# A change to a kernel

A Trainium2 kernel in raw Bass. Each change is traced through the code before it is run; then its result is given, and at the end why.

## The inputs

From the reference program:

~~~python
kernel_name = 'mk_gps_d2_gnn_r8_21a7ee'
~~~

The reference program's inputs, by name, type and shape:

~~~text
x: float32 [1250, 512]
src: int32 [20000]
dst: int32 [20000]
edge_attr_8: float32 [20000, 8]
L0_gnn_ln_g: float32 [512]
L0_gnn_ln_b: float32 [512]
L0_gnn_Wq: float32 [512, 512]
L0_gnn_bq: float32 [512]
L0_gnn_Wk: float32 [512, 512]
L0_gnn_bk: float32 [512]
L0_gnn_Wv: float32 [512, 512]
L0_gnn_bv: float32 [512]
L0_gnn_W1: float32 [512, 512]
L0_gnn_b1: float32 [512]
L0_gnn_W2: float32 [512, 512]
L0_gnn_b2: float32 [512]
L0_mix_Wqkv: float32 [1536, 512]
L0_mix_Wout: float32 [512, 512]
L0_mix_bout: float32 [512]
L0_ffn_Wg: float32 [512, 8]
L0_ffn_bg: float32 [8]
L0_ffn_W1: float32 [8, 512, 256]
L0_ffn_b1: float32 [8, 256]
L0_ffn_W2: float32 [8, 256, 512]
L0_ffn_b2: float32 [8, 512]
L1_gnn_W1l: float32 [512, 512]
L1_gnn_b1l: float32 [512]
L1_gnn_W1r: float32 [512, 512]
L1_gnn_W2l: float32 [512, 512]
L1_gnn_b2l: float32 [512]
L1_gnn_W2r: float32 [512, 512]
L1_gnn_ln1_w: float32 [512]
L1_gnn_ln1_b: float32 [512]
L1_gnn_ln2_w: float32 [512]
L1_gnn_ln2_b: float32 [512]
L1_mix_Wq: float32 [512, 512]
L1_mix_Wk: float32 [512, 512]
L1_mix_Wv: float32 [512, 512]
L1_mix_Wo: float32 [512, 512]
L1_mix_bo: float32 [512]
L1_mix_proj: float32 [266, 64]
L1_ffn_Wg: float32 [512, 16]
L1_ffn_bg: float32 [16]
L1_ffn_We: float32 [16, 512, 512]
L1_ffn_be: float32 [16, 512]
~~~

## The kernel

This version passes the check below. Parts that the changes do not touch are left out, as marked.

~~~python
from collections import namedtuple
from contextlib import ExitStack
import concourse.bass as bass
from concourse import mybir
import numpy as np
P = 128
N = 1250
D = 512
E = 20000
H = 8
HD = D // H
NT = 10
NP = NT * P
LAST = N - (NT - 1) * P
KC = D // P
# ... lines 16 to 19 left out
ST = 176
# ... lines 21 to 62 left out
    return c, np.broadcast_to(np.arange(NP, dtype=np.float16), (P, NP)).copy()
class Build:
    def __init__(self, nc, a, out):
        self.nc, self.a, self.out, self.stage = nc, a, out, 0
        self.where = {}
    def over(self, name, new, shape, dt=F32, words=0):
        return self.nc.alloc_sbuf_tensor_at(f"s{self.stage}_{new}", shape, dt, offset=self.where[name] + 4 * words)
    def tools(self, ctx, sems):
        nc = self.nc
        self.stage = n = self.stage + 1
        def sb(name, shape, dt=F32):
            self.where[name] = -(-nc.sbuf_base // 32) * 32
            return ctx.enter_context(nc.sbuf_tensor(f"s{n}_{name}", shape, dt))
        ps = lambda name, shape, dt=F32: ctx.enter_context(nc.psum_tensor(f"s{n}_{name}", shape, dt))
        self.held = held = []
        ctx.callback(self.clear, held)
        s = namedtuple("Semaphores", sems)(*[self.semaphore(f"{n}_{self.stage}") for n in sems.split()])
        return sb, ps, s
# ... lines 81 to 84 left out
    def semaphore(self, name):
        self.held.append(self.nc.alloc_semaphore(name))
        return self.held[-1]
def chain(eng, sem):
    n = [0]
    def link(ins):
        n[0] += 1
        ins.then_inc(sem, 1)
        eng.wait_ge(sem, n[0])
# ... lines 94 to 131 left out
class Norm:
# ... lines 133 to 153 left out
    def apply(self, out, rows, t):
        return self.nc.scalar.activation(out[:, t, :], rows[:, t, :], ACT.Identity, scale=self.ln[:, 1, t:t + 1],
                                         bias=self.ln[:, 2, t:t + 1])
# ... lines 157 to 176 left out
        return self.nc.scalar.activation(out, rows, ACT.Identity, scale=self.ln[:, n % 4, 2:3], bias=self.ln[:, n % 4, 3:4])
def row_chunks(w):
    return w.rearrange("(c p) n -> p c n", p=P)
def bcast(v, parts=P):
    return v.rearrange("(a n) -> a n", a=1).broadcast_to([parts, v.shape[0]])
def prepare(b, top):
# ... lines 183 to 208 left out
    with ExitStack() as ctx:
        sb, ps, s = b.tools(ctx, "cst_in iota_in x_in ids_in ew_in gb_in zeroed stats roots root2 scaled xn tp tp_free onehot "
                                "chain_v counted offs_ps based pairs mm mm_free ids rec_ready pad_ready zero_in "
                                "pad_out kv_sb consts lnb")
        w_in = [b.semaphore(f"w_in{i}") for i in range(2)]
# ... lines 214 to 228 left out
        bias = sb("bias", [P, 2, D])
# ... lines 230 to 233 left out
        before = sb("before", [EP, EP], BF16)
# ... lines 235 to 298 left out
        def _(act):
# ... lines 300 to 319 left out
            for t in range(NT):
                nc.scalar.activation(xn[:, t, :], b.R0[:, t, :], ACT.Identity, scale=ln[:, 1, t:t + 1],
                                     bias=ln[:, 2, t:t + 1]).then_inc(s.xn, 1)
# ... lines 323 to 330 left out
        def _(dve):
            link = chain(dve, s.chain_v)
            v = nc.vector
            v.memset(b.R0[96:P, NT - 1, :], 0.0).then_inc(s.zeroed, 1)
# ... lines 335 to 346 left out
            v.tensor_copy(identb[:, :], ident).then_inc(s.consts, 1)
# ... lines 348 to 379 left out
            v.tensor_tensor(base[1], by_tile, base[0], ALU.subtract).then_inc(s.based, 1)
# ... lines 381 to 387 left out
            def place(g):
                t0 = 12 * g
                nt = sum(k for _, k in GROUPS[g])
                for t, k in GROUPS[g]:
# ... lines 392 to 397 left out
                    v.tensor_tensor(pick[:, 0:k, EP:WB].rearrange("p t (i l) -> p t i l", i=2),
                                    src[:, :, EP:WB].rearrange("p t (i l) -> p t i l", i=2),
                                    oh[:EP, t:t + k, HI:].unsqueeze(2).broadcast_to([EP, k, 2, LO]), ALU.mult).then_inc(s.mm_free, 1)
# ... lines 401 to 408 left out
            def project(i, t):
# ... lines 410 to 412 left out
                if t < 0:
                    dve.wait_ge(w_in[i], 32)
                    v.tensor_tensor(bias[:, i, :], src[:, :], bias[:, i, :], ALU.add).then_inc(s.mm_free, 1)
# ... lines 416 to 420 left out
                v.scalar_tensor_tensor(out=kvs[:, j % 4, :], in0=src[:, :], scalar=b.rs[:, t:t + 1],
                                       in1=bias[:, i, :], op0=ALU.mult, op1=ALU.add).then_inc(s.kv_sb, 1)
# ... lines 423 to 431 left out
            v.tensor_copy(lnb[:, :, :], b.cols[:, KC:2 * KC].unsqueeze(2).broadcast_to([P, KC, P])).then_inc(s.lnb, 1)
# ... lines 433 to 442 left out
        def _(pe):
# ... lines 444 to 462 left out
            pe.wait_ge(s.consts, 1)
# ... lines 464 to 508 left out
def linear_attention(b, top):
    nc, a, cst = b.nc, b.a, b.cst
    ident = cst[:, 0:128]
    with ExitStack() as ctx:
        sb, ps, s = b.tools(ctx, "fa fa_free fd fd_free kmax kexp qsub qexp qn v_in krow qT_in ctx_in cv ca "
                                "dst_oh dst_ps dst_sb deg_out deg_in degmax q_in")
        w_in = [b.semaphore(f"mw_in{i}") for i in range(3)]
# ... lines 516 to 544 left out
        def _(sp):
            for i in (1, 0, 2):
                sp.dma_start(w[i][:, :, :], row_chunks(a["L0_mix_WqkvT"])[:, :, i * D:(i + 1) * D]).then_inc(w_in[i], 16)
# ... lines 548 to 567 left out
        def _(pe):
# ... lines 569 to 583 left out
            def rows(dst, wi, t, sem):
# ... lines 585 to 674 left out
        def _(dve):
# ... lines 676 to 704 left out
            for t in range(NT):
                dve.wait_ge(s.fd, t + 1)
                link(nc.vector.tensor_reduce(hm[:, t, 0, :], heads(bank[4 + t % 4][:, :]), AX.X, ALU.max))
                nc.vector.tensor_tensor(heads(q[:, t, :]), heads(bank[4 + t % 4][:, :]), each(hm[:, t, 0, :]),
                                        ALU.subtract).then_inc(s.qsub, 1)
# ... lines 710 to 736 left out
def edge_scores(b, top):
# ... lines 738 to 741 left out
    b.vals = psb("vals", [P, NT, D])
    b.den = psb("den", [P, NT, 3 * H])
    b.fold = top.enter_context(ExitStack())
    psb, _, _ = b.tools(b.fold, "")
    b.w12 = psb("w12", [P, KC, D])
    b.b12 = psb("b12", [P, D])
# ... lines 748 to 750 left out
    b.W = psb("W", [P, ST, H])
    b.identb = psb("identb", [P, P], BF16)
    b.w12_in = b.semaphore("w12_in")
    b.w1T, b.w2 = b.over("AT", "w1T", [P, KC, D], F32, KC * NP), b.over("AT", "w2", [P, KC, D], F32, KC * (NP + D))
    with ExitStack() as ctx:
        sb, ps, s = b.tools(ctx, "loaded loaded1 qh ql identb zeroed ids idsT dist away ohT qe prod red wv_in vs vs_free v_sb")
        KB = 8
        arrived = [b.semaphore(f"k_in{i}") for i in range(KB)]
# ... lines 759 to 764 left out
        kbuf = [sb(f"kbuf{i}", [P, D]) if i % 2 else b.over("vals", f"kbuf{i}", [P, D], F32, i // 2 * D) for i in range(KB)]
        v_out = [b.semaphore(f"v_out{i}") for i in range(2)]
# ... lines 767 to 770 left out
        V_FROM, V_EVERY = 12, 3
# ... lines 772 to 774 left out
        recs, W, cst = b.recs, b.W, b.cst
# ... lines 776 to 779 left out
        def _(sp):
            by_lane = b.rec_dram.rearrange("(p t) w -> p t w", p=P)
            sp.dma_start(recs[:, 0:KB, :], by_lane[:, 0:KB, :]).then_inc(s.loaded, 16)
            sp.dma_start(recs[:, KB:ST, :], by_lane[:, KB:ST, :]).then_inc(s.loaded1, 16)
            sp.dma_start(wv[:, :, :], row_chunks(a["L0_gnn_Wv"])).then_inc(s.wv_in, 16)
            sp.dma_start(bv[:, :], bcast(a["L0_gnn_bv"])).then_inc(s.wv_in, 16)
            sp.wait_ge(s.ql, NT)
            sp.dma_start(b.w2[:, :, :], row_chunks(a["L0_gnn_W2"])).then_inc(b.w12_in, 16)
# ... lines 788 to 791 left out
            sp.dma_start(b.w1T[:, :, :], row_chunks(a["L0_gnn_W1T"])).then_inc(b.w12_in, 16)
# ... lines 793 to 806 left out
        def _(act):
            def one_hots(v):
                w = P * len(quad(v))
                act.wait_ge(s.dist, v + 1)
                nc.scalar.activation(away[v % 2][:, 0:w], psD[v % 2][:, 0:w], ACT.Square, bias=cst[:, 603:604], scale=-1.0).then_inc(s.away, 1)
# ... lines 812 to 814 left out
                nc.scalar.activation(ohT[v % 2][:, 0:w], away[v % 2][:, 0:w], ACT.Relu, bias=cst[:, 129:130], scale=-1.0).then_inc(s.ohT, 1)
            for j in range(NT):
                nc.scalar.activation(qh[:, j, :], q_rows[:, j, :], ACT.Copy).then_inc(s.qh, 1)
            act.wait_ge(s.zeroed, 1)
# ... lines 819 to 824 left out
        def _(dve):
            nc.vector.tensor_copy(b.identb[:, :], cst[:, 0:128]).then_inc(s.identb, 1)
            nc.vector.memset(idsT[1][:, :], 0.0).then_inc(s.zeroed, 1)
            nc.vector.memset(W[:, TILES:ST, :], 0.0)
            for j in range(NT):
                dve.wait_ge(s.qh, j + 1)
                nc.vector.tensor_tensor(ql[:, j, :], q_rows[:, j, :], qh[:, j, :], ALU.subtract).then_inc(s.ql, 1)
# ... lines 832 to 849 left out
            for t in range(TILES):
                k, rest = divmod(t - V_FROM - V_EVERY * KC, V_EVERY * KC)
# ... lines 852 to 903 left out
def edge_softmax(b, top):
# ... lines 905 to 910 left out
    b.v_arrived = [b.semaphore(f"v_in{i}") for i in range(VB)]
    with ExitStack() as ctx:
        sb, ps, s = b.tools(ctx, "c srep_s tpw tps evac ends sel selc carried squared minus back spread tb fin less fw fw_free row1")
# ... lines 914 to 928 left out
        b1 = sb("b1", [P, KC, P])
        bank = [ps(f"sb{i}", [P, D]) for i in range(8)]
        W, recs = b.W, b.recs
# ... lines 932 to 941 left out
        def _(dve):
            link = chain(dve, s.c)
            v = nc.vector
            v.tensor_copy(srep[:, :, :, :], recs[:, 0:ST, 3].rearrange("p (t g) -> p g t", t=16).unsqueeze(2).broadcast_to([P, G, H, 16])).then_inc(s.srep_s, 1)
# ... lines 946 to 989 left out
            def subtract(n):
                g0, g1 = third(n)
                dve.wait_ge(s.fin, n + 1)
                v.tensor_tensor(by_group(g0, g1), Wg[:, g0:g1, :, :].rearrange("p g h t -> p t (g h)"),
                                bank[3 + n][:, 0:(g1 - g0) * P].rearrange("p (x t) -> p t x", t=16), ALU.subtract).then_inc(s.less, 1)
# ... lines 995 to 1001 left out
        def _(pool):
            nc.gpsimd.tensor_copy(b1[:, :, :], b.cols[:, 8:8 + KC].unsqueeze(2).broadcast_to([P, KC, P])).then_inc(s.row1, 1)
# ... lines 1004 to 1042 left out
        def _(act):
# ... lines 1044 to 1056 left out
            for q, e in ((0, 0), (1, P - 1)):
                for g in range(G):
                    last = nc.scalar.activation(M[q][:, g, :], Ft[:, g, :], ACT.Square, bias=Ft[:, g, e:e + 1], scale=-1.0)
# ... lines 1060 to 1062 left out
                folded(b.w12[:, q, :])
            folded(b.w12[:, 2, :])
# ... lines 1065 to 1068 left out
            folded(b.w12[:, 3, :])
            folded(b.b12[:, :])
            act.wait_ge(s.tpw, 3)
def gather_values(b, t):
    k = t % len(b.vbuf)
# ... lines 1074 to 1100 stand in the diff
                sp.wait_ge(s.stored, 16 * (j + 1))
        @block.gpsimd
        def _(pool):
            for t in range(VB, TILES):
                pool.wait_ge(made[t % 2], (t - VB) // 2 + 1)
                gather_values(b, t)
        @block.vector
        def _(dve):
# ... lines 1109 to 1119 stand in the diff
                i, u = t % 2, t // 2
                if t % PART == 0:
                    split(t // PART)
                if t >= 2:
                    dve.wait_ge(s.used, t - 1)
                nc.vector.tensor_scalar(ohd[i][:, :], b.iota_h[:, :], recs[:, t, 1:2], None, ALU.is_equal)
                nc.vector.tensor_scalar(ohf[i][:, :], b.cst[:, 128:256], recs[:, t, 0:1], None, ALU.is_equal).then_inc(oh_s[i], 1)
                dve.wait_ge(arrived[t % VB], 16 * (t // VB + 1))
# ... lines 1128 to 1133 stand in the diff
                i, u = t % 2, t // 2
                into = lambda k, w: acc[:, bass.ds(g & 1, 1), k, 0:w].rearrange("p s w -> p (s w)") if t else acc[:, 0, k, 0:w]
                pe.wait_ge(s.ready, g + 1)
                pe.wait_ge(oh_s[i], u + 1)
# ... lines 1138 to 1144 stand in the diff
        def _(act):
            def clear(j):
                for k, w in enumerate(WIDE):
                    last = nc.scalar.activation(acc[:, j % 2, k, 0:w], zeros[:, 0:w], ACT.Copy)
                last.then_inc(s.ready, 1)
            act.wait_ge(s.zeroed, 1)
# ... lines 1151 to 1156 stand in the diff
                else:
                    act.wait_ge(s.used, TILES)
                if j >= 2:
                    act.wait_ge(s.stored, 16 * (j - 1))
                    act.wait_ge(s.rounded, j - 1)
                pV, pA = acc[:, j % 2, 3, :], acc[:, j % 2, :, :]
                for out, src in ((b.vals[:, j, :], pV), (b.den[:, j, :], pA[:, 2, 256:256 + 3 * H])):
                    nc.scalar.activation(out, src, ACT.Copy).then_inc(s.kept, 1)
                for k, (c0, cw) in enumerate(CH):
                    nc.scalar.activation(A32[j % 2][:, c0:c0 + cw], pA[:, k, 0:cw], ACT.Copy).then_inc(s.counts, 1)
                if j + 2 < NT:
                    act.wait_ge(s.kept, 2 * (j + 1))
                    act.wait_ge(s.counts, 3 * (j + 1))
                    clear(j + 2)
                act.wait_ge(s.counts, 3 * (j + 1))
                nc.scalar.activation(b.AT[:, j, :], A32[j % 2][:, :], ACT.Copy).then_inc(s.rounded, 1)
            act.wait_ge(s.kept, 2 * NT)
            act.wait_ge(s.rounded, NT)
    b.ring.close()
    b.mid.close()
def expert_in(sp, b, e):
    sp.dma_start(b.wall[:, e, 0:2 * D].rearrange("p (c n) -> p c n", c=KC), row_chunks(b.a["L0_ffn_W1"][e])).then_inc(b.wall_in, 16)
    sp.dma_start(b.wall[:, e, 2 * D:4 * D].rearrange("p (c n) -> p c n", c=2), row_chunks(b.a["L0_ffn_W2"][e])).then_inc(b.wall_in, 16)
# ... lines 1180 to 1182 left out
def block_in(nc, b, k, out, x_in):
    nc.gpsimd.indirect_dma_start(out=out, out_offset=None, in_=b.x_rows,
                                 in_offset=bass.IndirectOffsetOnAxis(ap=b.rows[:, k:k + 1], axis=0)).then_inc(x_in[k % 4], 16)
def attention_out(b, top):
# ... lines 1187 to 1189 left out
    psb, _, _ = b.tools(b.route, "")
    b.wall = psb("wall", [P, EXP0, 4 * D])
    b.rows = b.over("den", "rows", [P, BLOCKS], I32, 128)
    b.experts = b.over("den", "experts", [P, 4], I32, 160)
    b.b1 = psb("b1", [P, EXP0, HID0])
    b.x_rows = nc.dram_tensor("x_rows", (NP, D), F32).ap()
# ... lines 1196 to 1216 stand in the diff
        ix8, two, mp = sb("ix8", [P, 8], U32), b.over("wr_in", "two", [P, NT, 2, EXP0], F32, 2 * D + 160), sb("mp", [P, 2, EXP0])
        run, late = sb("run", [P, EXP0]), sb("late", [P, EXP0])
        rank = sb("rank", [P, NT, 2])
        rank_i = b.over("vals", "rank_i", [P, 3, 2 * NT], I32, 5 * D + 248)
        hi, lo = b.over("vals", "hi", [P, 2, 2 * NT], F32, 5 * D + 312), b.over("vals", "lo", [P, 2 * NT], F32, 5 * D + 352)
        lower, all1 = (b.over("wr_in", n, [P, P], BF16, o) for n, o in (("lower", 2 * D + 320), ("all1", 2 * D + 384)))
        ends = sb("ends", [P, 2])
        per_e, per_i = sb("per_e", [P, 3, EXP0]), sb("per_i", [P, EXP0], I32)
        b.pos, b.best = b.over("den", "pos", [P, NT, 2], I32), b.over("den", "best", [P, NT, 2], F32, 24)
        b.comb = b.over("den", "comb", [P, NT, EXP0], F32, 48)
        NB = BLOCKS + 1
        at_lane = b.over("vals", "at_lane", [P, 2 * NT, P], F16)
        in_block = b.over("vals", "in_block", [P, 2 * NT, NB], F16, 3 * D)
        node = b.over("vals", "node", [P, NT], F16, 3 * D + 560)
        pick = b.over("vals", "pick", [P, 2 * NT, EXP0], BF16, 3 * D + 840)
        of_b = b.over("vals", "of_b", [P, 2, NB], F32, 3 * D + 920)
        per_b = b.over("vals", "per_b", [P, NB, EXP0], F32, 5 * D)
        total = b.over("vals", "total", [P, 2, NT], F32, 5 * D + 224)
        packed = sb("packed", [P, 4])
        norm = RowNorm(nc, sb, "x1", s.stats, s.sd, s.scaled)
        bank = [ps(f"bank{i}", [P, D]) for i in range(8)]
        _, _, z = b.tools(ctx, "xt xts hid hb gel ht hts sec ysb wl_in")
        XB, YB = 4, 3
        x_in = [b.semaphore(f"x_in{i}") for i in range(XB)]
        y_out = [b.semaphore(f"y_out{i}") for i in range(YB)]
        over = lambda name, shape, words: b.over("xnT", name, shape, F32, words)
# ... lines 1243 to 1247 left out
        xg = [b.vals[:, i, :] for i in range(XB)]
# ... lines 1249 to 1251 left out
        vals, R0, mixT = b.vals, b.R0, b.xnT
        each = lambda x, nt: x.unsqueeze(2).broadcast_to([P, nt, EXP0])
        col = lambda x, nt: x.broadcast_to([P, nt, EXP0])
        block = ctx.enter_context(nc.Block())
# ... lines 1256 to 1268 stand in the diff
                if t == NT - 1:
                    sp.wait_ge(s.fd, NT)
                    for e in range(EARLY, EXP0):
                        expert_in(sp, b, e)
                sp.wait_ge(s.xf, t + 1)
                sp.dma_start(b.x_rows[t * P:(t + 1) * P, :], vals[:, t, :]).then_inc(s.kept if t < 6 else s.stored, 16)
            for k in range(BLOCKS):
                sp.wait_ge(z.ysb, k + 1)
                sp.dma_start(y_slots[k * P:(k + 1) * P, :], y[k % YB][:, :]).then_inc(y_out[k % YB], 16)
                if k == 2:
                    sp.wait_ge(s.routed, 1)
                    sp.dma_start(b.wl[:, :, :], row_chunks(a["L1_gnn_W1lT"])).then_inc(z.wl_in, 16)
                    for c in range(KC):
                        sp.dma_start(b.wr[c], a["L1_gnn_W1rT"][c * P:(c + 1) * P, :]).then_inc(z.wl_in, 16)
            sp.wait_ge(z.wl_in, 16 * (KC + 1))
            for i in range(YB):
                sp.wait_ge(y_out[i], 16 * len(range(i, BLOCKS, YB)))
# ... lines 1286 to 1294 stand in the diff
                x = mixT[:, :, t * P:(t + 1) * P]
                nc.gpsimd.tensor_copy(mixh[:, :, :], x).then_inc(s.mixh, 1)
                pool.wait_ge(s.mixh, t + 1)
                nc.gpsimd.tensor_tensor(mixl[:, :, t * P:(t + 1) * P], x, mixh[:, :, :], ALU.subtract).then_inc(s.mixl, 1)
# ... lines 1299 to 1304 stand in the diff
                biased(t)
            pool.wait_ge(s.kept, 16 * 6)
            pool.wait_ge(s.stored, 16 * (NT - 6))
            pool.wait_ge(s.rows, 1)
# ... lines 1309 to 1312 left out
                block_in(nc, b, k, xg[k % XB], x_in)
        @block.vector
        def _(dve):
# ... lines 1316 to 1333 stand in the diff
            link(v.tensor_scalar(ends[:, 0:1], pidx, float(LAST), None, ALU.is_lt))
            link(v.tensor_scalar(ends[:, 1:2], pidx, float(LAST), 2.0 * P, ALU.is_ge, ALU.mult))
            full = Emptier(dve, bank[3:5], s.fd, s.fd_free)
            turned_v = Emptier(dve, bank[0:2], s.fv_half, s.fv_free)
            def low(t):
                src = turned_v.take()
                if t >= 2:
                    dve.wait_ge(s.fd, t - 1)
                turned_v.done(v.tensor_tensor(vTl[t % 2][:, :, :], src[:, :].rearrange("p (c n) -> p c n", c=KC), vTh[t % 2][:, :, :],
# ... lines 1343 to 1351 stand in the diff
                full.done(v.tensor_tensor(R0[:, t, :], R0[:, t, :], src[:, :], ALU.add))
                full.all_done()
                norm.stats(dve, link, R0[:, t, :], t)
            def choose(t):
# ... lines 1356 to 1363 left out
                link(v.tensor_tensor(two[:, t, :, :], e8.unsqueeze(1).broadcast_to([P, 2, EXP0]),
                                     chosen[:, :].unsqueeze(2).broadcast_to([P, 2, EXP0]), ALU.is_equal))
                if t == NT - 1:
                    link(v.tensor_tensor(late[:, :], two[:, t, 0, :], two[:, t, 1, :], ALU.add))
                    v.tensor_scalar(both[:, t, :], late[:, :], ends[:, 0:1], None, ALU.mult).then_inc(s.sums, 1)
                else:
                    v.tensor_tensor(both[:, t, :], two[:, t, 0, :], two[:, t, 1, :], ALU.add).then_inc(s.sums, 1)
            def ranks(t):
# ... lines 1372 to 1376 left out
                link(v.tensor_tensor(mp[:, :, :], two[:, t, :, :], place[:, :].unsqueeze(1).broadcast_to([P, 2, EXP0]), ALU.mult))
                link(v.tensor_reduce(rank[:, t, :], mp[:, :, :], AX.X, ALU.add))
            pairs = lambda x: x.rearrange("p t k -> p (t k)")
            wide = lambda x, m, n: x.unsqueeze(2).broadcast_to([P, m, n])
            def places(t0, t1):
                n, m = slice(2 * t0, 2 * t1), 2 * (t1 - t0)
                if t0 == 0:
                    dve.wait_ge(s.kept, 16 * 6)
# ... lines 1385 to 1391 left out
            def lanes(t0, t1):
                n, m = slice(2 * t0, 2 * t1), 2 * (t1 - t0)
                link(v.tensor_tensor(at_lane[:, n, :], wide(lo[:, n], m, P), iota.unsqueeze(1).broadcast_to([P, m, P]), ALU.is_equal))
                if t0 == 0:
                    link(v.tensor_scalar(node[:, :], b.iota_h[:, 0:NT * P:P], pidx, None, ALU.add))
                ids = node[:, t0:t1].unsqueeze(2).unsqueeze(3).broadcast_to([P, t1 - t0, 2, P])
                lanes_of = at_lane[:, n, :].rearrange("p (t k) n -> p t k n", k=2)
# ... lines 1399 to 1405 stand in the diff
                        low(t + 1)
                if t >= 2:
                    choose(t - 2)
# ... lines 1409 to 1429 left out
            link(v.tensor_tensor(first, upto, nblk, ALU.subtract))
            link(v.tensor_tensor(pick[:, :, :], two[:, :, :, :].rearrange("p t k e -> p (t k) e"), first.unsqueeze(1).broadcast_to([P, 2 * NT, EXP0]),
# ... lines 1432 to 1436 left out
            v.tensor_tensor(in_block[:, :, :], wide(hi[:, 1, :], 2 * NT, NB), iota[:, 0:NB].unsqueeze(1).broadcast_to([P, 2 * NT, NB]),
                            ALU.is_equal).then_inc(s.hot, 1)
# ... lines 1439 to 1448 left out
            dve.wait_ge(s.inv, 1)
            v.tensor_copy(b.rows[:, :], lgb[0][:, 0:BLOCKS]).then_inc(s.rows, 1)
# ... lines 1451 to 1454 left out
            v.tensor_tensor(lgs[:, :, :], lgs[:, :, :], top8[:, :, 0:1].broadcast_to([P, NT, EXP0]), ALU.subtract).then_inc(s.shifted, 1)
            dve.wait_ge(s.expd, 2)
# ... lines 1457 to 1467 left out
            def biased(k):
# ... lines 1469 to 1472 left out
                v.tensor_tensor(pre[k % 2][:, :], hidb[k % 2][:, 0:HID0], b.b1[:, bass.ds(e, 1), :].rearrange("p e n -> p (e n)"),
# ... lines 1474 to 1486 left out
        def _(act):
            turned_v = Emptier(act, bank[0:2], s.fv, s.fv_half)
            full = Emptier(act, bank[2:3], s.fa, s.fa_free)
            def high(t):
                src = turned_v.take()
# ... lines 1492 to 1504 stand in the diff
                    src = full.take()
                    full.done(nc.scalar.activation(mixT[:, :, (t - 1) * P:t * P], src[:, :].rearrange("p (c n) -> p c n", c=KC), ACT.Copy))
# ... lines 1507 to 1510 left out
            act.wait_ge(s.shifted, 1)
            nc.scalar.activation(lgs[:, :, :], lgs[:, :, :], ACT.Exp).then_inc(s.expd, 1)
            nc.scalar.activation(b.best[:, :, :], b.best[:, :, :], ACT.Exp).then_inc(s.expd, 1)
# ... lines 1514 to 1539 left out
        def _(pe):
# ... lines 1541 to 1543 left out
            def turn(fill, t):
                dst = fill.take()
                for c in range(KC):
                    last = nc.tensor.transpose(dst[:, c * P:(c + 1) * P], vals[:, t, c * P:(c + 1) * P], ident)
# ... lines 1548 to 1553 left out
            def counts(t):
                pe.wait_ge(s.sums, t + 1)
                if t:
                    pe.wait_ge(s.pf_free, t)
                o = 32 * (t % 2)
# ... lines 1559 to 1568 stand in the diff
                    counts(t - 3)
                if t >= 2:
                    logits(t - 2)
                if 3 <= t < NT:
                    counts(t - 3)
                if t < NT:
                    dst = fd.take()
                    pe.wait_ge(s.mixl, t + 1)
                    xh, xl = chunks(mixh, 0, P), tile(mixl, t)
                    product(nc, dst[:, :], xh + xl + xh, chunks(woh) * 2 + chunks(wol), last=False).then_inc(s.wo_used, 1)
                    pe.wait_ge(s.fv_free, t + 1)
# ... lines 1580 to 1586 stand in the diff
                    turn(fa, t - 1)
            counts(NT - 1)
            pe.wait_ge(s.lg_free, NT)
            pe.wait_ge(s.hot, 4)
            order = [*range(0, 12), *range(16, 2 * NT), *range(12, 16)]
            for i, n in enumerate(order):
                if n == 12:
                    pe.wait_ge(s.hot, 5)
                last = nc.tensor.matmul(lgb[0][:, 0:NB], at_lane[:, n, :], in_block[:, n, :],
                                        start=(i == 0), stop=(i == 2 * NT - 1))
            last.then_inc(s.inv, 1)
# ... lines 1598 to 1652 left out
def sage(b, top):
    nc, a, cst = b.nc, b.a, b.cst
    ident = cst[:, 0:128]
    with ExitStack() as ctx:
        sb, ps, s = b.tools(ctx, "fa fa_free fy fy_half fy_free fd fd_free stats sd scaled xn z_in hn hw hb h1 cv  "
# ... lines 1658 to 1669 left out
        xT_in = [b.semaphore(f"xT_in{i}") for i in range(len(CH))]
# ... lines 1671 to 1676 left out
        g_in = [b.semaphore(f"g_in{i}") for i in range(GB)]
# ... lines 1678 to 1701 left out
        def _(sp):
# ... lines 1703 to 1707 left out
            for i in range(2):
                if i:
# ... lines 1710 to 1713 left out
                    sp.dma_start(wl[:, :, :], row_chunks(a["L1_gnn_W2lT"])).then_inc(s.w_in, 16)
# ... lines 1715 to 1718 left out
                sp.dma_start(vec[:, 0, :], bcast(a[VEC[i][0]])).then_inc(s.b_in, 16)
                if i:
                    sp.wait_ge(s.h1, NT)
                for j in (1, 2):
                    sp.dma_start(vec[:, j, :], bcast(a[VEC[i][j]])).then_inc(s.lnv_in, 16)
            sp.wait_ge(s.fd, 3 * NT)
            sp.dma_start(wv[:, :, :], row_chunks(a["L1_mix_Wv"])).then_inc(s.wv_in, 16)
# ... lines 1726 to 1730 left out
            sp.dma_start(wk[:, :, :], row_chunks(a["L1_mix_Wk"])).then_inc(s.wk_in, 16)
        @block.tensor
        def _(pe):
# ... lines 1734 to 1764 left out
            def parts(fill, t, high, low):
# ... lines 1766 to 1805 left out
        def _(act):
# ... lines 1807 to 1836 left out
            for layer, rows in ((0, h), (1, xn)):
# ... lines 1838 to 1844 left out
                for t in range(NT + 1):
                    if t < NT:
                        norm.root(act, NT * (layer + 1) + t)
                    if t:
                        norm.apply(act, rows[:, t - 1, :], rows[:, t - 1, :], NT * (layer + 1) + t - 1).then_inc(s.hn, 1)
# ... lines 1850 to 1874 left out
        def _(dve):
# ... lines 1876 to 1881 left out
            v.tensor_tensor(comb3[:, :, EXP0:2 * EXP0], b.comb[:, :, :], comb3[:, :, 0:EXP0], ALU.subtract).then_inc(s.c24, 1)
# ... lines 1883 to 1889 left out
            def h_low(t):
# ... lines 1891 to 1893 left out
                v.tensor_tensor(xlo[t % 2][:, :, :], xf[:, :, :], xhi[t % 2][:, :, :], ALU.subtract).then_inc(s.xlo, 1)
            def y_low_and_z(layer, t):
                src = fy.take()
                fy.done(v.tensor_tensor(y_lo[:, t, :], src[:, :], y_hi[:, t, :], ALU.subtract))
                if t == 0:
                    dve.wait_ge(s.b_in, 16 * (layer + 1))
# ... lines 1900 to 1922 left out
            for layer, out in ((0, h), (1, xn)):
# ... lines 1924 to 1929 left out
                for t in range(NT + 3):
# ... lines 1931 to 1938 left out
                    if layer and 5 <= t < 5 + len(CH):
                        c0, cw = CH[t - 5]
                        dve.wait_ge(s.xh, t - 4)
                        v.tensor_tensor(xl[:, :, c0:c0 + cw], xnT[:, :, c0:c0 + cw], xh[:, :, c0:c0 + cw], ALU.subtract).then_inc(s.xl, 1)
                    if layer and t in (3, 4):
                        for c in range(2 * t - 6, 2 * t - 4):
                            dve.wait_ge(s.wvh, c + 1)
                            v.tensor_tensor(wvl[:, c, :], wv[:, c, :], wvh[:, c, :], ALU.subtract).then_inc(s.wvl, 1)
# ... lines 1947 to 1955 left out
            for c in range(KC):
                dve.wait_ge(s.wkh, c + 1)
                v.tensor_tensor(wkl[:, c, :], wk[:, c, :], wkh[:, c, :], ALU.subtract).then_inc(s.wkl, 1)
        @block.gpsimd
        def _(pool):
# ... lines 1961 to 1966 left out
            def w_low(c):
                pool.wait_ge(s.whi, c + 1)
                if c < KC:
                    nc.gpsimd.tensor_tensor(wll[:, c, :], wl[:, c, :], wlh[:, c, :], ALU.subtract).then_inc(s.wll, 1)
                else:
                    nc.gpsimd.tensor_tensor(wrl[c - KC], wr[c - KC], wrh[:, c - KC, :], ALU.subtract).then_inc(s.wrl, 1)
# ... lines 1973 to 1992 left out
def performer(b, top):
# ... lines 1994 to 1998 left out
    with ExitStack() as ctx:
        sb, ps, s = b.tools(ctx, "w_in whs wls p_in p_zero ones_in bo biased cv "
# ... lines 2001 to 2027 left out
        kmax, kb, qmax, qb, den, rd = (sb(n, [P, NT, H]) for n in ("kmax", "kb", "qmax", "qb", "den", "rd"))
# ... lines 2029 to 2033 left out
        we_in = [b.semaphore(f"we_in{c}") for c in range(KC)]
        wg, bg, be = sb("wg", [P, KC, EXP1]), sb("bg", [1, EXP1]), sb("be", [P, D])
        sums, mean = sb("sums", [P, KC, NT]), sb("mean", [P, KC])
# ... lines 2037 to 2049 left out
        def _(sp):
            W = ("L1_mix_Wq", "L1_mix_Wo")
            sp.wait_ge(s.p_zero, 1)
            for i in range(2):
                sp.dma_start(pj[i * HD:(i + 1) * HD, i, :], a["L1_mix_projT"]).then_inc(s.p_in, 16)
            for i in range(2):
                if i:
                    sp.wait_ge(s.wls, i)
                sp.dma_start(wst[:, :, :], row_chunks(a[W[i]])).then_inc(s.w_in, 16)
                if i == 0:
                    sp.dma_start(bo[:, :], bcast(a["L1_mix_bo"])).then_inc(s.bo, 16)
                    sp.dma_start(wg[:, :, :], row_chunks(a["L1_ffn_Wg"])).then_inc(s.g_in, 16)
                    sp.dma_start(bg[:, :], bcast(a["L1_ffn_bg"], 1)).then_inc(s.g_in, 16)
# ... lines 2063 to 2074 left out
        def _(pool):
            g = nc.gpsimd
            g.memset(pj[:, :, :], 0.0).then_inc(s.p_zero, 1)
            def split(i):
# ... lines 2079 to 2081 left out
                g.tensor_tensor(WL[i + 1][:, :, :], wst[:, :, :], WH[i + 1][:, :, :], ALU.subtract).then_inc(s.wls, 1)
# ... lines 2083 to 2085 left out
            pool.wait_ge(s.used, 2 * NT)
            split(0)
            for k, (t0, nt, h) in enumerate(GH):
                for t in range(nt):
                    if t == 0:
                        pool.wait_ge(s.rden, k + 1)
# ... lines 2092 to 2102 left out
        def _(pe):
# ... lines 2104 to 2145 left out
            for r in range(2):
                for t in range(NT + 2):
# ... lines 2148 to 2153 left out
                    if t >= 2:
# ... lines 2155 to 2159 left out
                        last.then_inc(s.used, 1)
# ... lines 2161 to 2190 left out
            for k in range(len(GH) + 3):
                dashes(k, (0, 1, 2))
                if k >= 3:
# ... lines 2194 to 2201 left out
                    last.then_inc(s.used, 1)
# ... lines 2203 to 2244 left out
        def _(act):
# ... lines 2246 to 2258 left out
            for r in range(2):
                for t in range(NT):
                    n = r * NT + t
                    if n >= 3:
                        act.wait_ge(s.used, n - 2)
# ... lines 2264 to 2266 left out
                act.wait_ge(s.used, (r + 1) * NT)
# ... lines 2268 to 2280 left out
            for k in range(len(GH) + 3):
# ... lines 2282 to 2289 left out
                if k >= 3:
                    t0, nt, h = GH[k - 3]
                    if h % 2:
                        act.wait_ge(s.used, 2 * NT + k - 2)
                        f(xh[:, h // 2, t0 * P:(t0 + nt) * P], bank[6 + ((k - 3) // 2) % 2][:, 0:nt * P], ACT.Copy).then_inc(s.oq_half, 1)
                if 2 <= k < len(GH) + 2:
                    t0, nt, h = GH[k - 2]
                    if k >= 4:
                        act.wait_ge(s.used, 2 * NT + k - 3)
# ... lines 2299 to 2316 left out
            act.sem_inc(s.sums, 1)
# ... lines 2318 to 2325 left out
        def _(dve):
# ... lines 2327 to 2354 left out
            v.tensor_scalar(kb[:, :, :], diag[:, 0, :, :], -1.0, g1[:, 1:2], ALU.mult, ALU.subtract).then_inc(s.kbias, 1)
# ... lines 2356 to 2359 left out
            dve.wait_ge(s.used, 2 * NT)
# ... lines 2361 to 2366 left out
            for k in range(len(GH) + 3):
                if 1 <= k <= len(GH):
# ... lines 2369 to 2371 left out
                    for t in range(nt):
                        if before - nt + t:
                            dve.wait_ge(s.scr, before - nt + t)
                        v.scalar_tensor_tensor(out=scratch[:, :], in0=eq[(k - 1) % 3][:, t, :], scalar=EPS, in1=ks[:, h, :],
                                               op0=ALU.add, op1=ALU.mult, accum_out=den[:, t0 + t, h:h + 1]).then_inc(s.scr, 1)
                    dve.wait_ge(s.scr, before)
                    v.reciprocal(rd[:, t0:t0 + nt, h:h + 1], den[:, t0:t0 + nt, h:h + 1]).then_inc(s.rden, 1)
                if k < len(GH):
                    t0, nt, h = GH[k]
                    for t in range(t0, t0 + nt):
# ... lines 2382 to 2385 left out
                        v.tensor_tensor(qb[:, t, h:h + 1], qmax[:, t, h:h + 1], diag[:, 1, t, h:h + 1], ALU.subtract).then_inc(s.qbias, 1)
# ... lines 2387 to 2462 left out
~~~

## The check

Each version is built for the chip and then run in the instruction-level simulator with its race detector on. The run must end, and the outputs must be finite and agree with the reference within bounds. A version can fail by a data race, a semaphore race, a deadlock, NaN or inf, wrong values, a read of memory that it has not written, or a refusal by the build. The simulator fills memory that was never written with NaN and refuses most reads of bytes that still belong to an earlier tile.

## Change 1, to the kernel above

~~~diff
--- before.py
+++ after.py
@@ -1074,27 +1074,37 @@
     b.nc.gpsimd.indirect_dma_start(out=b.vbuf[k][:, :], out_offset=None, in_=b.v_dram,
                                    in_offset=bass.IndirectOffsetOnAxis(ap=b.recs[:, t, 2:3].bitcast(I32), axis=0)
                                    ).then_inc(b.v_arrived[k], 16)
+def weigh(nc, b, t):
+    by_head = b.vals[:, t, :].rearrange("p (h d) -> p h d", h=H)
+    return nc.vector.tensor_tensor(by_head, by_head, b.den[:, t, 0:H].unsqueeze(2).broadcast_to([P, H, HD]), ALU.mult)
 def edge_sums(b, top):
     nc = b.nc
     with ExitStack() as ctx:
-        sb, ps, s = b.tools(ctx, "zeroed made0 made1 oh0 oh1 used ready kept counts rounded stored split cv")
+        sb, ps, s = b.tools(ctx, "zeroed made0 made1 oh0 oh1 used ready kept counts rounded stored split cv wo_in w12h woh")
         vbuf, arrived, VB = b.vbuf, b.v_arrived, len(b.vbuf)
         made, oh_s = (s.made0, s.made1), (s.oh0, s.oh1)
+        zeros = sb("zeros", [P, D])
+        sb("parts", [P, 3 * KC * D])
+        b.where_parts = b.where["parts"]
+        part_of = lambda i, n, dt: b.over("parts", n, [P, KC, D], dt, i * KC * D)
+        w12h, woh, wo, wol = part_of(0, "w12h", F32R), part_of(1, "woh", F32R), part_of(2, "wo", F32), part_of(2, "wol", F32R)
+        w12l = b.over("w12", "w12l", [P, KC, D], F32R)
+        b.w12h, b.w12l, b.woh, b.wol = w12h, w12l, woh, wol
         ohf = [sb(f"ohf{i}", [P, P]) for i in range(2)]
         ohb = [ohf[i][:, :].bitcast(BF16)[:, 1::2] for i in range(2)]
         ohd = [sb(f"ohd{i}", [P, NP], BF16) for i in range(2)]
         vw = [sb(f"vw{i}", [P, D]) for i in range(2)]
-        W3 = sb("W3", [P, ST, 3 * H], BF16)
-        rest = sb("rest", [P, ST, H])
-        zeros = sb("zeros", [P, D])
+        PART = ST // 8
+        W3 = [sb(f"W3_{i}", [P, PART, 3 * H], BF16) for i in range(2)]
+        rest = sb("rest", [P, PART, H])
         A32 = [sb(f"A32_{i}", [P, NP]) for i in range(2)]
         acc = ps("acc", [P, 2, 4, D])
         WIDE = (512, 512, 256 + 3 * H, D)
         recs, W = b.recs, b.W
-        PART = ST // 8
         block = ctx.enter_context(nc.Block())
         @block.sync
         def _(sp):
+            sp.dma_start(wo[:, :, :], row_chunks(b.a["L0_mix_WoutT"])).then_inc(s.wo_in, 16)
             for j in range(NT):
                 sp.wait_ge(s.counts, 3 * (j + 1))
                 sp.dma_start(b.AT_dram[:, j, :], A32[j % 2][:, :]).then_inc(s.stored, 16)
@@ -1109,11 +1119,13 @@
             link = chain(dve, s.cv)
             nc.vector.memset(zeros[:, :], 0.0).then_inc(s.zeroed, 1)
             def split(k):
-                part = slice(k * PART, (k + 1) * PART)
-                link(nc.vector.tensor_copy(W3[:, part, 0:H], W[:, part, :]))
-                link(nc.vector.tensor_tensor(rest[:, part, :], W[:, part, :], W3[:, part, 0:H], ALU.subtract))
-                link(nc.vector.tensor_copy(W3[:, part, H:2 * H], rest[:, part, :]))
-                nc.vector.tensor_tensor(W3[:, part, 2 * H:3 * H], rest[:, part, :], W3[:, part, H:2 * H],
+                w, w3 = W[:, k * PART:(k + 1) * PART, :], W3[k % 2]
+                if k >= 2:
+                    dve.wait_ge(s.used, (k - 1) * PART)
+                link(nc.vector.tensor_copy(w3[:, :, 0:H], w))
+                link(nc.vector.tensor_tensor(rest[:, :, :], w, w3[:, :, 0:H], ALU.subtract))
+                link(nc.vector.tensor_copy(w3[:, :, H:2 * H], rest[:, :, :]))
+                nc.vector.tensor_tensor(w3[:, :, 2 * H:3 * H], rest[:, :, :], w3[:, :, H:2 * H],
                                         ALU.subtract).then_inc(s.split, 1)
                 dve.wait_ge(s.split, k + 1)
             for t in range(TILES):
@@ -1128,6 +1140,17 @@
                 nc.vector.tensor_tensor(vw[i][:, :].rearrange("p (h d) -> p h d", h=H),
                                         vbuf[t % VB][:, :].rearrange("p (h d) -> p h d", h=H),
                                         W[:, t, :].unsqueeze(2).broadcast_to([P, H, HD]), ALU.mult).then_inc(made[i], 1)
+            dve.wait_ge(s.w12h, 1)
+            nc.vector.tensor_tensor(w12l[:, :, :], b.w12[:, :, :], w12h[:, :, :], ALU.subtract)
+            dve.wait_ge(s.woh, 1)
+            nc.vector.tensor_tensor(wol[:, :, :], wo[:, :, :], woh[:, :, :], ALU.subtract)
+            rden = b.den[:, :, 0:H]
+            dve.wait_ge(s.kept, 2 * NT)
+            link(nc.vector.tensor_tensor(rden, rden, b.den[:, :, H:2 * H], ALU.add))
+            link(nc.vector.scalar_tensor_tensor(out=rden, in0=rden, scalar=1e-16, in1=b.den[:, :, 2 * H:3 * H], op0=ALU.add, op1=ALU.add))
+            link(nc.vector.reciprocal(rden, rden))
+            for t in range(2):
+                link(weigh(nc, b, t))
         @block.tensor
         def _(pe):
             for t, g in groups_of(b, pe):
@@ -1138,7 +1161,7 @@
                 for k, (c0, cw) in enumerate(CH):
                     nc.tensor.matmul(into(k, cw), ohb[i], ohd[i][:, c0:c0 + cw], start=False, stop=False, skip_group_check=True)
                 den = acc[:, bass.ds(g & 1, 1), 2, 256:256 + 3 * H].rearrange("p s w -> p (s w)") if t else acc[:, 0, 2, 256:256 + 3 * H]
-                nc.tensor.matmul(den, ohb[i], W3[:, t, :], start=False, stop=False, skip_group_check=True)
+                nc.tensor.matmul(den, ohb[i], W3[t // PART % 2][:, t % PART, :], start=False, stop=False, skip_group_check=True)
                 pe.wait_ge(made[i], u + 1)
                 nc.tensor.matmul(into(3, D), ohf[i][:, :], vw[i][:, :], start=False, stop=False, skip_group_check=True).then_inc(s.used, 1)
         @block.scalar
@@ -1151,6 +1174,10 @@
             clear(0)
             clear(1)
             for j in range(NT):
+                if j == 1:
+                    nc.scalar.activation(w12h[:, :, :], b.w12[:, :, :], ACT.Copy).then_inc(s.w12h, 1)
+                    act.wait_ge(s.wo_in, 16)
+                    nc.scalar.activation(woh[:, :, :], wo[:, :, :], ACT.Copy).then_inc(s.woh, 1)
                 if j < NT - 1:
                     end = act.value_load(b.starts[0:1, j + 1:j + 2], min_val=1, max_val=TILES)
                     act.wait_ge(s.used, end)
@@ -1196,21 +1223,18 @@
     b.wall_in = b.semaphore("wall_in")
     with ExitStack() as ctx:
         sb, ps, s = b.tools(ctx, "fa fa_free fd fd_free fv fv_half fv_free lg lg_free pf pf_free b_in listed routed g_in normed biased stats sd scaled xf cv cp "
-                                "consts expd shifted sums hot inv rows stored kept w12h w12l woh wol wo_used mixh mixl vTl")
+                                "consts expd shifted sums hot inv rows stored kept wo_used mixh mixl vTl")
         EARLY = 4
-        wo_in = [b.semaphore(f"wo_in{c}") for c in range(KC)]
-        w12h, woh = (b.over("wall", n, [P, KC, D], F32R, (EARLY + i) * 4 * D) for i, n in enumerate(("w12h", "woh")))
-        wo, wol = (b.over("wall", n, [P, KC, D], dt, (EARLY + 2) * 4 * D) for n, dt in (("wo", F32), ("wol", F32R)))
-        w12l = b.over("w12", "w12l", [P, KC, D], F32R)
+        assert b.where["wall"] + 4 * EARLY * 4 * D == b.where_parts
+        w12h, w12l, woh, wol = b.w12h, b.w12l, b.woh, b.wol
         vTh, vTl = ([b.over("wall", f"{n}{i}", [P, KC, P], F32R, 7 * 4 * D + (2 * k + i) * D) for i in range(2)] for k, n in enumerate(("vTh", "vTl")))
         sb("gap", [P, 112])
         sb("wr_in", [P, 3 * D])
         b.wl = b.over("w12", "wl", [P, KC, D])
         wr_in = b.over("wr_in", "wr_rest", [P, 3, D])
         b.wr = [b.over("b12", "wr_first", [P, D])[:, :]] + [wr_in[:, i, :] for i in range(3)]
-        bias = b.over("wr_in", "bias", [P, 2, D])
+        bias, bout = b.over("wr_in", "bias", [P, 1, D]), b.over("b1", "bout", [P, D])
         mixh, mixl = b.over("wr_in", "mixh", [P, KC, P], F32R, D), b.over("xnT", "mixl", [P, KC, NP], F32R)
-        rden = b.over("wr_in", "rden", [P, NT, H], F32, 2 * D)
         wg, bg = sb("wg", [P, KC, EXP0]), sb("bg", [P, EXP0])
         place, both = sb("place", [P, EXP0]), sb("both", [P, NT, EXP0], BF16)
         lgs, top8, chosen = b.over("wr_in", "lgs", [P, NT, EXP0], F32, 2 * D + 80), sb("top8", [P, NT, 8]), sb("chosen", [P, 2])
@@ -1256,13 +1280,12 @@
         @block.sync
         def _(sp):
             sp.dma_start(bias[:, 0, :], bcast(a["L0_gnn_b2"])).then_inc(s.b_in, 16)
-            sp.dma_start(bias[:, 1, :], bcast(a["L0_mix_bout"])).then_inc(s.b_in, 16)
-            for c in range(KC):
-                sp.dma_start(wo[:, c, :], a["L0_mix_WoutT"][c * P:(c + 1) * P, :]).then_inc(wo_in[c], 16)
+            sp.dma_start(bout[:, :], bcast(a["L0_mix_bout"])).then_inc(s.b_in, 16)
             sp.dma_start(wg[:, :, :], row_chunks(a["L0_ffn_Wg"])).then_inc(s.g_in, 16)
             sp.dma_start(bg[:, :], bcast(a["L0_ffn_bg"])).then_inc(s.g_in, 16)
             for e in range(EARLY):
                 expert_in(sp, b, e)
+            sp.wait_ge(s.cp, 1)
             sp.dma_start(b.b1[:, :, :].rearrange("p e n -> p (e n)"), a["L0_ffn_b1"].rearrange("e n -> (e n)").unsqueeze(0).broadcast_to([P, EXP0 * HID0])
                          ).then_inc(b.wall_in, 16)
             for t in range(NT):
@@ -1286,9 +1309,6 @@
         @block.gpsimd
         def _(pool):
             link = chain(pool, s.cp)
-            pool.wait_ge(s.b_in, 32)
-            link(nc.gpsimd.tensor_tensor(bias[:, 0, :], bias[:, 0, :], bias[:, 1, :], ALU.add))
-            link(nc.gpsimd.tensor_tensor(bias[:, 0, :], bias[:, 0, :], b.b12[:, :], ALU.add))
             def mixed(t):
                 if t:
                     pool.wait_ge(s.wo_used, t)
@@ -1299,6 +1319,9 @@
             def biased(t):
                 nc.gpsimd.tensor_tensor(R0[:, t, :], R0[:, t, :], bias[:, 0, :], ALU.add).then_inc(s.biased, 1)
             mixed(0)
+            pool.wait_ge(s.b_in, 32)
+            link(nc.gpsimd.tensor_tensor(bias[:, 0, :], bias[:, 0, :], bout[:, :], ALU.add))
+            link(nc.gpsimd.tensor_tensor(bias[:, 0, :], bias[:, 0, :], b.b12[:, :], ALU.add))
             biased(0)
             for t in range(1, NT):
                 mixed(t)
@@ -1316,18 +1339,6 @@
             link = chain(dve, s.cv)
             v = nc.vector
             pidx, iota, e8 = cst[:, 603:604], cst[:, 128:256], cst[:, 784:792]
-            def weigh(t):
-                v.tensor_tensor(vals[:, t, :].rearrange("p (h d) -> p h d", h=H), vals[:, t, :].rearrange("p (h d) -> p h d", h=H),
-                                rden[:, t, :].unsqueeze(2).broadcast_to([P, H, HD]), ALU.mult).then_inc(s.normed, 1)
-            link(v.tensor_tensor(rden[:, :, :], b.den[:, :, 0:H], b.den[:, :, H:2 * H], ALU.add))
-            link(v.scalar_tensor_tensor(out=rden[:, :, :], in0=rden[:, :, :], scalar=1e-16, in1=b.den[:, :, 2 * H:3 * H],
-                                        op0=ALU.add, op1=ALU.add))
-            link(v.reciprocal(rden[:, :, :], rden[:, :, :]))
-            weigh(0)
-            weigh(1)
-            for c in range(KC):
-                dve.wait_ge(s.w12h, c + 1)
-                v.tensor_tensor(w12l[:, c, :], b.w12[:, c, :], w12h[:, c, :], ALU.subtract).then_inc(s.w12l, 1)
             v.tensor_scalar(lower[:, :], iota, pidx, None, ALU.is_gt)
             v.tensor_scalar(all1[:, :], iota, -1.0, None, ALU.is_gt)
             v.tensor_scalar(run[:, :], e8, 0.0, None, ALU.mult)
@@ -1343,9 +1354,6 @@
                                               ALU.subtract))
             low(0)
             low(1)
-            for c in range(KC):
-                dve.wait_ge(s.woh, c + 1)
-                v.tensor_tensor(wol[:, c, :], wo[:, c, :], woh[:, c, :], ALU.subtract).then_inc(s.wol, 1)
             def added(t):
                 dve.wait_ge(s.biased, t + 1)
                 src = full.take()
@@ -1399,7 +1407,7 @@
                 v.tensor_tensor(lanes_of, lanes_of, ids, ALU.mult).then_inc(s.hot, 1)
             for t in range(NT):
                 if t + 2 < NT:
-                    weigh(t + 2)
+                    weigh(nc, b, t + 2).then_inc(s.normed, 1)
                 if t:
                     norm.scales(dve, link, t - 1)
                     if t + 1 < NT:
@@ -1492,13 +1500,8 @@
                 if t >= 2:
                     act.wait_ge(s.fd, t - 1)
                 turned_v.done(nc.scalar.activation(vTh[t % 2][:, :, :], src[:, :].rearrange("p (c n) -> p c n", c=KC), ACT.Copy))
-            for c in range(KC):
-                nc.scalar.activation(w12h[:, c, :], b.w12[:, c, :], ACT.Copy).then_inc(s.w12h, 1)
             high(0)
             high(1)
-            for c in range(KC):
-                act.wait_ge(wo_in[c], 16)
-                nc.scalar.activation(woh[:, c, :], wo[:, c, :], ACT.Copy).then_inc(s.woh, 1)
             for t in range(NT + 1):
                 if t:
                     norm.apply(act, vals[:, t - 1, :], R0[:, t - 1, :], t - 1).then_inc(s.xf, 1)
@@ -1559,10 +1562,7 @@
                 nc.tensor.matmul(pfb[:, o:o + EXP0], lower[:, :], both[:, t, :], start=True, stop=True)
                 nc.tensor.matmul(pfb[:, o + 16:o + 16 + EXP0], all1[:, :], both[:, t, :], start=True, stop=True).then_inc(s.pf, 1)
             for t in range(2):
-                pe.wait_ge(s.normed, t + 1)
                 turn(fv, t)
-            pe.wait_ge(s.wol, KC)
-            pe.wait_ge(s.w12l, KC)
             pe.wait_ge(s.g_in, 32)
             for t in range(NT + 2):
                 if t >= NT:
@@ -1580,7 +1580,7 @@
                     xh, xl = chunks(vTh[t % 2], 0, P), chunks(vTl[t % 2], 0, P)
                     fd.done(product(nc, dst[:, :], xh + xl + xh, chunks(w12h) * 2 + chunks(w12l), first=False))
                 if t + 2 < NT:
-                    pe.wait_ge(s.normed, t + 3)
+                    pe.wait_ge(s.normed, t + 1)
                     turn(fv, t + 2)
                 if 1 <= t <= NT:
                     pe.wait_ge(s.xf, t)
~~~

### Trace

1. Hunks in order.
- `weigh(nc, b, t)` becomes a free function; it reads `b.den[:, t, 0:H]` and scales `b.vals[:, t, :]` in place.
- `edge_sums`: new semaphores `wo_in w12h woh`; `zeros` first, then `parts` [P, 3·KC·D]; views `w12h`, `woh`, `wo`/`wol` over `parts`, `w12l` over `w12`; `W3` becomes two [P, PART, 3H] buffers, `rest` shrinks; SP loads `wo`.
- `split(k)` writes `W3[k % 2]`, waits `s.used`.
- DVE tail: `w12l`, `wol`, reciprocal in `b.den[:, :, 0:H]`, `weigh` 0 and 1.
- PE reads `W3[t // PART % 2][:, t % PART, :]`.
- ACT at `j == 1` writes `w12h`, `woh`.
- `attention_out`: drops semaphores `w12h w12l woh wol`, `wo_in`; address assert; `bias` [P,1,D], `bout` over `b1`; `rden` removed.
- SP: `bout` load, `sp.wait_ge(s.cp, 1)` before the `b1` load.
- Pool: bias adds move after `mixed(0)`.
- DVE, ACT, PE: old splits and waits removed; `s.normed` wait becomes `t + 1`.

2. `W3` ring. PART = 176 // 8 = 22. `split(k)` runs at t = 22k. Tile t reads buffer (t // 22) % 2, row t % 22: t = 21 gives buffer 0 row 21, t = 22 buffer 1 row 0, t = 44 buffer 0 row 0. Can `split(2)` overwrite buffer 0 while PE reads it? It waits `s.used >= 22`: tiles 0..21 have incremented on the `into(3, D)` matmul, issued after the `den` matmul. The Trainium skill, TensorE: Matmul & The Clock Gate, states that matmuls start and end in program order, so that increment covers the `den` read. At k = 7 the wait is 132, covering tiles 110..131, the last readers of buffer 1. Exact.

3. Deadlock on that wait? At t = 44 DVE has already passed `s.used >= 42` for t = 43, so 22 is met. PE reading `W3`: it waits `oh_s[i]`, incremented by a DVE op issued after `dve.wait_ge(s.split, k + 1)`. Closed.

4. Single `rest`. `split(k+1)` rewrites it; its last reader in `split(k)` carries `s.split`, and DVE waited on that count. Ordered.

5. ACT at `j == 1`. `w12h` copies `b.w12`, written by `folded(...)` in the earlier `edge_softmax` stage. `woh` waits `s.wo_in >= 16`, one DMA on its own semaphore. j = 1 is reached once `s.used` passes the first `end`, which needs of DVE's work only its loop; DVE waits `s.w12h` after its loop, so there is no cycle.

6. `w12l = w12 - w12h`, written over `w12`'s own bytes with the same shape. ACT's read of `w12` ends at `s.w12h`, which DVE waits for. `wol` overlays `wo` likewise; `s.woh >= 1` covers both ACT's read and, through ACT's `wo_in` wait, the DMA. Neither op increments a semaphore; both precede linked ops in the same block, and their readers sit in the next block. The block-end synchronisation is not printed; `b.AT`, `b.vals` and `b.den` cross the same boundary with only a local wait.

7. `rden` in place. ACT writes `b.vals[:, j]` and `b.den[:, j]` with two `s.kept` increments per j, total 20 = 2·NT; DVE waits 20. The three ops are linked. `s.cv` has one incrementer, and `link` keeps counting from 3 per split. Columns H:3H are read only. `weigh` 0 and 1 are linked and touch `vals` rows 0 and 1 after `s.kept`. DVE operands are all SBUF, starting at partition 0.

8. Moved read of `den` in `attention_out`. `weigh(t + 2)` now reads `b.den[:, t+2, 0:8]`, words 24(t+2)..24(t+2)+7, up to words 216..223 at t = 7. Overlays on `den`: `pos` words 0..19, `best` 24..43, `comb` 48..127 (EXP0 = 8 by `e8`), `rows` from 128, `experts` 160..163. Rows 0 and 1 (words 0..47) were consumed in `edge_sums`, so `pos` and `best` are free, even if `choose` writes `best` inside the loop. `comb` overlaps rows 2..5, `rows` and `experts` rows 5..6. `b.rows` is written after `dve.wait_ge(s.inv, 1)`, after the loop. The writes of `comb` and `experts` are left out; the printed exp of `lgs` and `best` follows the loop. Each `weigh` also has its `s.normed` waited by PE, whose later increments DVE waits on.

9. `s.normed`. Increments now come only from tiles 2..9: tile t+2 gives count t+1. PE waits t+1 before `turn(fv, t + 2)`: t = 0 waits 1 for tile 2, t = 7 waits 8 for tile 9. Total 8. Matches. Tiles 0 and 1 were weighed in the earlier block.

10. Removed PE waits `s.wol`, `s.w12l`: these carried only the weight splits, now finished a block earlier. `s.g_in` stays.

11. Address assert. 4·4·2048 = 32768 bytes past `wall` must equal `parts`. Before `parts` in `edge_sums` lies `zeros`, 2048 bytes; `b.ring` and `b.mid` are still open then and closed before `wall` is allocated, so they must span 30720 bytes plus whatever precedes `wall`. Their sizes are left out, so the sum cannot be formed. Given the assert, the three parts land on experts 4, 5, 6 (2048 words each), the same places as the old views. Experts 0..3 load below them; experts 4..7 load after `sp.wait_ge(s.fd, NT)`, which follows the last product reading these weights.

12. Space in `edge_sums`: +24576 (`parts`); `W3` 8448 → 2×1056 = 2112; `rest` 5632 → 704. Net +13312 bytes. The total cannot be formed.

13. `bout` over `b1`: 512 words, inside `b1` when EXP0·HID0 ≥ 512. `expert_in` puts W1 as 4 chunks over 1024 words, so HID0 = 256 and `b1` has 2048 words. Can the `b1` load overwrite `bout` early? SP waits `s.cp >= 1`, incremented by the first `link`, the add that reads `bout`; `mixed(0)` uses only `s.mixh` and `s.mixl`, so count 1 is that add. Closed. No cycle: `b_in` DMAs are issued before the wait, and `mixed(0)` at t = 0 waits only on `s.mixh`.

14. `s.b_in >= 32`: two DMAs, full count. `bias` is `wr_in` words 0..511, `mixh` 512..1023; `mixed(0)` now writes `mixh` before the wait, and no DMA targets those words any more since `bias[:, 1]` is gone. The second `link` completes before `biased(0)` reads `bias`. The later wait on `wall_in` count is unchanged: the same DMAs increment it.

15. Weighing. No printed line shows an unordered access, a miscounted wait or an unwritten read. The riskiest new accesses are the `b1` load over `bout`, closed by `sp.wait_ge(s.cp, 1)`, and the `W3` reuse, closed by `dve.wait_ge(s.used, (k - 1) * PART)`. What remains open is the address assert and SBUF space, resting on unprinted sizes. The forecast is a pass.

Verdict before the run: it passes the check (chance of passing: 70 in 100).

### Result

The version passed the check. It also gave the right result on a Trainium2 chip.

## Why change 1 passed

A near version read memory that it had not written, or went out of bounds:

~~~text
RuntimeError: Attempt to read data for sbuf tensor s13_woh_18679 (id: 148) accessed memory that's potentially conflicting with
  - s11_woh_8703 (line 69, 
~~~

From that version to this one:

~~~diff
--- before.py
+++ after.py
@@ -1090,4 +1090,5 @@
         w12h, woh, wo, wol = part_of(0, "w12h", F32R), part_of(1, "woh", F32R), part_of(2, "wo", F32), part_of(2, "wol", F32R)
         w12l = b.over("w12", "w12l", [P, KC, D], F32R)
+        b.w12h, b.w12l, b.woh, b.wol = w12h, w12l, woh, wol
         ohf = [sb(f"ohf{i}", [P, P]) for i in range(2)]
         ohb = [ohf[i][:, :].bitcast(BF16)[:, 1::2] for i in range(2)]
@@ -1226,7 +1227,5 @@
         EARLY = 4
         assert b.where["wall"] + 4 * EARLY * 4 * D == b.where_parts
-        w12h, woh = (b.over("wall", n, [P, KC, D], F32R, (EARLY + i) * 4 * D) for i, n in enumerate(("w12h", "woh")))
-        wol = b.over("wall", "wol", [P, KC, D], F32R, (EARLY + 2) * 4 * D)
-        w12l = b.over("w12", "w12l", [P, KC, D], F32R)
+        w12h, w12l, woh, wol = b.w12h, b.w12l, b.woh, b.wol
         vTh, vTl = ([b.over("wall", f"{n}{i}", [P, KC, P], F32R, 7 * 4 * D + (2 * k + i) * D) for i in range(2)] for k, n in enumerate(("vTh", "vTl")))
         sb("gap", [P, 112])
~~~

The weakest place is the hand-over of the four weight halves between stages. `edge_sums` now writes `w12h` and `woh` on ACT at `j == 1`, and `w12l` and `wol` on DVE after its loop; PE reads them in `attention_out` through `chunks(woh) * 2 + chunks(wol)` and `chunks(w12h) * 2 + chunks(w12l)`. The lines `b.w12h, b.w12l, b.woh, b.wol = w12h, w12l, woh, wol` and `w12h, w12l, woh, wol = b.w12h, b.w12l, b.woh, b.wol` make the reader use the very tensors that were written.

The near version rebuilt them with `b.over`, on `wall` for `w12h`, `woh` and `wol` and on `w12` for `w12l`; each call allocates a new tensor named for the current stage. The assert places the views on `wall` at the same addresses, yet the message refuses a read of `s13_woh_18679` as conflicting with `s11_woh_8703`: the bytes were written under the earlier name and never under the new one. The rule comes from the check and the message: bytes belong to the tensor that last wrote them. In the original kernel the same `over` lines were safe because ACT and DVE wrote those views within `attention_out` before PE read them. On a chip the near version would likely read the right bytes (not run). The wait `sp.wait_ge(s.cp, 1)` keeps the `b1` load off `bout`.

The trace in hindsight. One clause of step 14 is false: a DMA does still target the words of `mixh`, since `b.wr[2]` is `wr_in[:, 1, :]`, but it is issued only after `sp.wait_ge(s.routed, 1)`. No other step is found false. Steps 2, 9 and 13 carried the forecast: waits 22 and 132, eight `s.normed` increments, `s.cp` count 1 all recount correctly. The trace missed the risk the near version shows: steps 6, 10 and 11 tested addresses and ordering of the weight halves, and none asked under which tensor name `attention_out` reads them; the handle lines on `b` went unquoted. Steps 5, 6, 8, 11 and 12 rested on left-out lines, and step 13 inferred HID0 = 256 from `expert_in`. The result settles the assert and the SBUF space; no race was reported at the block boundary or on the `den` overlays.

To carry over. When a producer moves to an earlier stage and its consumer stays behind, check that the consumer reads the same tensor handle that was written; a fresh `over` view at the same address is a different tensor to the simulator, and most reads of it are refused unless it was written under that name.
